# A change to a kernel

A Trainium2 kernel in raw Bass. Each change is traced through the code before it is run; then its result is given, and at the end why.

## The inputs

The reference program's inputs, by name, type and shape:

~~~text
x: float32 [16, 128, 128]
ctx_1024: float32 [16, 77, 128]
mask_BxS2_bf1: bool [16, 77]
g_xattn: float32 [2]
g_ffn: float32 [2]
L0_xattn_Wq: float32 [128, 16, 64]
L0_xattn_Wk: float32 [128, 16, 64]
L0_xattn_Wv: float32 [128, 16, 64]
L0_xattn_Wo: float32 [16, 64, 128]
L0_ffn_gate_w: float32 [128, 8]
L0_ffn_c_fc: float32 [8, 128, 512]
L0_ffn_fc_bias: float32 [8, 1, 512]
L0_ffn_c_proj: float32 [8, 512, 128]
L0_ffn_proj_bias: float32 [8, 1, 128]
L1_xattn_Wq: float32 [128, 128]
L1_xattn_bq: float32 [128]
L1_xattn_Wk: float32 [128, 128]
L1_xattn_bk: float32 [128]
L1_xattn_Wv: float32 [128, 128]
L1_xattn_bv: float32 [128]
L1_xattn_Wo: float32 [128, 128]
L1_xattn_bo: float32 [128]
L1_ffn_gate_w: float32 [16, 128]
L1_ffn_Wg: float32 [16, 256, 128]
L1_ffn_Wu: float32 [16, 256, 128]
L1_ffn_Wd: float32 [16, 128, 256]
L1_ffn_Ws_g: float32 [256, 128]
L1_ffn_Ws_u: float32 [256, 128]
L1_ffn_Ws_d: float32 [128, 256]
~~~

## The kernel

This version passes the check below. Parts that the changes do not touch are left out, as marked.

~~~python
from contextlib import ExitStack
import numpy as np
import concourse.bass as bass
from concourse import mybir
ALU = mybir.AluOpType
ACT = mybir.ActivationFunctionType
AX = mybir.AxisListType.X
F32 = mybir.dt.float32
BF16 = mybir.dt.bfloat16
U32 = mybir.dt.uint32
U8 = mybir.dt.uint8
P = 128
NB = 16
TK = 77
NH = 16
GH = 4
NG = NH // GH
D0 = 64
D1 = P // NH
BANK = 512
E0 = 8
F0 = 512
# ... lines 23 to 29 left out
KEY = 2 * NB * P
ROUND = 1.5 * 2.0 ** 30
MINUS = -10000.0
EPS = 1e-5
KM_CHUNKS = [(0, 6), (6, 5), (11, 5)]
STOP = 4
C_ID, C_TRI, C_HM, C_REV, C_IOTA, C_KEY, C_BLK, C_PI, C_MR, C_POW, C_END = np.cumsum([0, P, P, NH, E0, P, E0 * ST0, 2 * NB, 1, 1, 2])
# ... lines 37 to 49 left out
def ge(eng, sem, value):
    if isinstance(value, int) and value <= 0:
        return
    eng.wait_ge(sem, value)
def sweep(eng, n, step, width=2, head=None):
    head = head or width
    for r in range(head):
        step(r, r % width)
    with eng.Fori(0, (n - head) // width - 1) as i:
        for r in range(width):
            step(i * width + head + r, r)
    for r in range(width):
        step(n - width + r, r)
def is_last(b, n):
    return isinstance(b, int) and b == n - 1
def program(nc, x, ctxT, maskb, gates, consts, w0kq, w0v, w0o, gw0, fc0, fb0, pj0, pb0,
            w1q, w1k, w1v, w1o, b1q, b1k, b1v, b1o, gw1, wg1, wu1, wd1, wsg, wsu, wsd, out):
    xn_dram = nc.dram_tensor("normalised_rows", (NB * P, P), F32, kind="Internal").ap()
    y_dram = nc.dram_tensor("expert_results", (2 * NB * P, P), F32, kind="Internal").ap()
    with ExitStack() as stack:
        def sb(name, shape, dt=F32):
            return stack.enter_context(nc.sbuf_tensor(name, shape, dt))
        def sem(name):
            return stack.enter_context(nc.semaphore(name))
        bank = [stack.enter_context(nc.psum_tensor(f"bank{i}", [P, BANK], F32)) for i in range(8)]
        def part(big, start, shape):
            n = int(np.prod(shape))
            v = big[:, start:start + n]
            if len(shape) > 1:
                names = "abcd"[:len(shape)]
                v = v.rearrange(f"p ({' '.join(names)}) -> p {' '.join(names)}",
                                **{k: s for k, s in zip(names[1:], shape[1:])})
            return v, start + n
# ... lines 83 to 98 left out
        xq = sb("xq", [P, 2, P])
        xqT = sb("xqT", [P, 2, P])
        m_sb = sb("m_sb", [P, 2, P])
        big_a = sb("big_a", [P, NB * NH * TK])
# ... lines 103 to 167 left out
        xn4, o = part(big_a, o, (NB, P))
        xn4T, o = part(big_a, o, (NB, P))
        hot1, o = part(big_a, o, (NB, E1, CAP1))
        o1 = 0
# ... lines 172 to 185 left out
        owT, o3 = part(big_a, o3, (2, 2, P))
        eos, o3 = part(big_a, o3, (2, SLOTS1))
        eoT, o3 = part(big_a, o3, (2, 2, P))
        hss, o3 = part(big_a, o3, (2, F1))
        yo = xnT
        assert o <= NB * NH * TK and o1 <= after_attention1 and o2 <= NB * NH * (D0 + 1) and o3 <= after_attention1 + NB * P
        gw1s = sb("gw1s", [P, E1])
        mx1 = sb("mx1", [P, NB])
        sel1b = sb("sel1b", [P, NB, E1], BF16)
        top8 = sb("top8", [P, 2, 8])
        gw_of = [gw0s, gw1s]
        ne_of = [E0, E1]
        wss = sb("wss", [P, 3, F1])
        names = """x_in con_in gate_in ctx_in w0v_in w0o_in small_in pb_in mask_in w1_in consts_ready gate_ready
            ones_ready v0_ready pads_ready zero_dram wkq_in0 wkq_in1 wkq_in2 wkq_in3 m_ps m_ready km_ps km_dve
            v_ps v_act v_dve dve_chain pool_chain ln_var ln_std stats k1_ps k1_act k1_ready v1_ps v1_ready
            mask_ready lg_ready rank_in rank_ps ew_in ew_ready pos_ready key_ready dve_pos lo_ready hi_ready
            id_ps get_ready put_ready put_even put_odd y_in0 y_in1 y_in2 y_in3 fe_even fe_odd xe_even xe_odd
            t_ps t_ready up_ps up_ready dn_ps y_ready sc1_in sc1_exp sc1_ready st_ps st_sb sel_ready se_ps
            sel_rows pos_ps hot_ready xst_ready gt_ps gt_ready we_in ring_up ring_down gu_ps ge_ready h_ready
            eo_ps eo_ready ow_ready es_ready tt_ps tt_ready et_ready sgu_ps sg_act sg_out sh_ready fin_ps
            y_out_ready out_even out_odd""".split()
        S = {n: sem(n) for n in names}
        def attention_sems(k):
            names = """xs_ready xt_ps xnT_ready sc_ready max_ready sub_ready exp_ready
                pt_ps pT_ready po_ps rcp_ready on_ready ot_ps oT_ready wo_done x_ready
                bst_ready mv_ready root_steps rows_ready rowsT_ps rowsT_ready logits_ps"""
            names += (" q_ps qT_ready kb_ready rows_kept rowsT_kept sum_steps mv_in_ready" if k == 1
                      else " rows_even rows_odd")
            return {n: sem(f"a{k}_{n}") for n in names.split()}
        layers = [
            dict(k=0, dh=D0, nhalf=2, chunks=4, scale=D0 ** -0.5, sem=attention_sems(0), v=v0, wo=wo0, gate=0),
            dict(k=1, dh=D1, nhalf=1, chunks=1, scale=1.0, sem=attention_sems(1), v=v1, wo=w1[:, 3:4, :], gate=1),
        ]
        b_sc, b_pt, b_po, b_ot, b_y, b_xt = bank[0:2], bank[2:4], bank[4], bank[5], bank[6], bank[7]
        def attention_pe(pe, L):
            s, dh, k1 = L["sem"], L["dh"], L["k"] == 1
            def turn_x(b, p):
                pe.wait_ge(s["xs_ready"], b + 1)
                ge(pe, s["qT_ready"] if k1 else s["xnT_ready"], b)
                pe.transpose(b_xt[:, 0:P], xs[:, p, :], ident).then_inc(s["xt_ps"], 1)
            def queries(b, p):
                pe.wait_ge(s["xnT_ready"], b + 1)
                pe.matmul(b_xt[:, 0:P], w1[:, 0, :], xnT[:, p, :], start=True, stop=True).then_inc(s["q_ps"], 1)
            def scores(b, g, p):
                if g == 0:
                    pe.wait_ge(s["qT_ready"] if k1 else s["xnT_ready"], b + 1)
                    if k1:
                        pe.wait_ge(s["kb_ready"], b + 1)
                o = b_sc[g % 2][:, 0:GH * TK]
                if k1:
                    pe.matmul(o, qT[:, p, :], kbd[:, p, GH * g:GH * g + GH, :], start=True, stop=False)
                    pe.matmul(o.rearrange("p (h t) -> p h t", h=GH), ones[:, :],
                              mrow[:, b:b + 1, :].broadcast_to([P, GH, TK]) if isinstance(b, int)
                              else mrow[:, bass.ds(b, 1), :].broadcast_to([P, GH, TK]),
                              start=False, stop=True).then_inc(s["sc_ready"], 1)
                else:
                    pe.matmul(o, xnT[:, p, :], km[:, b, GH * g:GH * g + GH, :],
                              start=True, stop=True).then_inc(s["sc_ready"], 1)
            def turn_p(b, g):
                u = b * NG + g
                pe.wait_ge(s["exp_ready"], u + 1)
                ge(pe, s["pT_ready"], u - 1)
                for h in range(GH):
                    last = pe.transpose(b_pt[g % 2][0:TK, P * h:P * h + P], pr[:, g % 2, h, :], ident)
                last.then_inc(s["pt_ps"], 1)
            def values(b, g):
                u = b * NG + g
                pe.wait_ge(s["pT_ready"], u + 1)
                ge(pe, s["on_ready"], u)
                for h in range(GH):
                    last = pe.matmul(b_po[:, h * (dh + 1):(h + 1) * (dh + 1)], pT[:, g % 2, h, :],
                                     L["v"][:, b, GH * g + h, :], start=True, stop=True)
                last.then_inc(s["po_ps"], 1)
            nhalf, chunks = L["nhalf"], L["chunks"]
            def turn_o(b, p, hf):
                n = b * nhalf + hf
                pe.wait_ge(s["on_ready"], b * NG + (hf + 1) * (NG // nhalf))
                ge(pe, s["oT_ready"], n)
                for c in range(chunks):
                    at = P * (hf * chunks + c)
                    last = pe.transpose(b_ot[:, P * c:P * c + P], on[:, p, at:at + P], ident)
                last.then_inc(s["ot_ps"], 1)
            def project(b, hf):
                n = b * nhalf + hf
                pe.wait_ge(s["oT_ready"], n + 1)
                if hf == 0:
                    ge(pe, s["x_ready"], b)
                for c in range(chunks):
                    last = pe.matmul(b_y[:, 0:P], oT[:, hf, P * c:P * c + P], L["wo"][:, hf * chunks + c, :],
                                     start=(hf == 0 and c == 0), stop=(hf == nhalf - 1 and c == chunks - 1))
                last.then_inc(s["wo_done"], 1)
            ne = ne_of[L["k"]]
            def turn_rows(b, p):
                pe.wait_ge(s["rows_ready"], b + 1)
                ge(pe, s["rowsT_ready"], b)
                pe.transpose(b_xt[:, P:2 * P], xq[:, p, :], ident).then_inc(s["rowsT_ps"], 1)
            def gate_logits(b, p):
                pe.wait_ge(s["rowsT_ready"], b + 1)
                at = 2 * P + b * ne
                o = b_xt[:, at:at + ne] if isinstance(b, int) else b_xt[:, bass.ds(at, ne)]
                pe.matmul(o, xqT[:, p, :], gw_of[L["k"]][:, :], start=True, stop=True).then_inc(s["logits_ps"], 1)
            turn_x(0, 0)
            if k1:
                queries(0, 0)
            scores(0, 0, 0)
            scores(0, 1, 0)
            def batch(b, p):
                first, last, early = isinstance(b, int) and b == 0, is_last(b, NB), isinstance(b, int) and b < 2
                for g in range(NG):
                    turn_p(b, g)
                    if g < NG - 2:
                        scores(b, g + 2, p)
                    elif not last:
                        scores(b + 1, g + 2 - NG, 1 - p)
                    if not last and g == 0:
                        turn_x(b + 1, 1 - p)
                    if not last and k1 and g == 1:
                        queries(b + 1, 1 - p)
                    if not first and g == 0 and nhalf == 2:
                        turn_o(b - 1, 1 - p, 0)
                    if not first and g == 1:
                        turn_o(b - 1, 1 - p, nhalf - 1)
                    if not early and g == 3:
                        turn_rows(b - 2, p)
                    if g > 0:
                        values(b, g - 1)
                    elif not first:
                        values(b - 1, NG - 1)
                    if not first and g == 1 and nhalf == 2:
                        project(b - 1, 0)
                    if not first and g == 2:
                        project(b - 1, nhalf - 1)
                    if not early and g == 3:
                        gate_logits(b - 2, p)
            sweep(pe, NB, batch, head=4)
            values(NB - 1, NG - 1)
            for hf in range(nhalf):
                turn_o(NB - 1, 1, hf)
                project(NB - 1, hf)
                if hf == nhalf - 1:
                    turn_rows(NB - 2, 0)
                    gate_logits(NB - 2, 0)
            turn_rows(NB - 1, 1)
            gate_logits(NB - 1, 1)
        def attention_dve(dve, L):
            s, dh, k1, nhalf = L["sem"], L["dh"], L["k"] == 1, L["nhalf"]
            def stage(b, p):
                ge(dve, s["xt_ps"], b - 1)
                if k1:
                    dve.wait_ge(s["root_steps"], b * 6 + 6)
                    nc.vector.tensor_scalar(xs[:, p, :], xr[:, b, :], mv[:, p, 1, 0:1], vr[:, p, 2, 1:2],
                                            ALU.subtract, ALU.mult).then_inc(s["xs_ready"], 1)
                    return
                nc.vector.tensor_scalar(xs[:, p, :], xr[:, b, :], mean[:, b:b + 1] if isinstance(b, int) else mean[:, bass.ds(b, 1)],
                                        rstd[:, b:b + 1] if isinstance(b, int) else rstd[:, bass.ds(b, 1)],
                                        ALU.subtract, ALU.mult).then_inc(s["xs_ready"], 1)
            def softmax_in(b, g):
                u = b * NG + g
                dve.wait_ge(s["sc_ready"], u + 1)
                ge(dve, s["sub_ready"], u - 1)
                sc = b_sc[g % 2][:, 0:GH * TK].rearrange("p (h t) -> p h t", h=GH)
                nc.vector.tensor_reduce(nmx[:, g % 2, :], sc, AX, ALU.max, negate=True).then_inc(s["max_ready"], 1)
                dve.wait_ge(s["max_ready"], u + 1)
                ge(dve, s["pt_ps"], u - 1)
                nc.vector.tensor_tensor(pr[:, g % 2, :, :], sc,
                                        nmx[:, g % 2, :].unsqueeze(2).broadcast_to([P, GH, TK]),
                                        ALU.add).then_inc(s["sub_ready"], 1)
            def normalise(b, g, p):
                u = b * NG + g
                dve.wait_ge(s["po_ps"], u + 1)
                ge(dve, s["on_ready"], u - 1)
                po = b_po[:, 0:GH * (dh + 1)].rearrange("p (h d) -> p h d", h=GH)
                nc.vector.reciprocal(rs[:, g % 2, :], po[:, :, dh]).then_inc(s["rcp_ready"], 1)
                dve.wait_ge(s["rcp_ready"], u + 1)
                if g == 0:
                    ge(dve, s["ot_ps"], (b - 1) * nhalf)
                o = on[:, p, GH * g * dh:GH * (g + 1) * dh].rearrange("p (h d) -> p h d", h=GH)
                nc.vector.tensor_tensor(o, po[:, :, 0:dh], rs[:, g % 2, :].unsqueeze(2).broadcast_to([P, GH, dh]),
                                        ALU.mult).then_inc(s["on_ready"], 1)
            def residual(b):
                dve.wait_ge(s["wo_done"], (b + 1) * nhalf)
                gt = gate_t[:, L["gate"]:L["gate"] + 1]
                if k1:
                    ge(dve, s["x_ready"], b)
                    nc.vector.scalar_tensor_tensor(ytmp[:, :], b_y[:, 0:P], gt, gbo[:, :], ALU.mult,
                                                   ALU.add).then_inc(S["dve_chain"], 1)
                    chain[0] += 1
                    dve.wait_ge(S["dve_chain"], chain_at(b))
                    nc.vector.tensor_tensor(xr[:, b, :], ytmp[:, :], xr[:, b, :], ALU.add).then_inc(s["x_ready"], 1)
                else:
                    nc.vector.scalar_tensor_tensor(xr[:, b, :], b_y[:, 0:P], gt, xr[:, b, :], ALU.mult,
                                                   ALU.add).then_inc(s["x_ready"], 1)
            def stats_of(b, p):
                dve.wait_ge(s["x_ready"], b + 1)
                ge(dve, s["mv_ready"], b - 1)
                nc.vector.bn_stats(bst[:, p, :], xr[:, b, :]).then_inc(s["bst_ready"], 1)
                dve.wait_ge(s["bst_ready"], b + 1)
                ge(dve, s["rows_ready"], b - 1)
                nc.vector.bn_aggr(mv[:, p, 0, :], bst[:, p, :]).then_inc(s["mv_ready"], 1)
            def rows_of(b, p):
                dve.wait_ge(s["root_steps"], (b + 4 if k1 else b) * 6 + 6)
                ge(dve, s["rowsT_ps"], b - 1)
                if k1:
                    ge(dve, s["rows_kept"], b - 1)
                else:
                    ge(dve, s["rows_odd" if p else "rows_even"], (b - p) * 8)
                nc.vector.tensor_scalar(xq[:, p, :], xr[:, b, :], mv[:, p, 0, 0:1], vr[:, p, 2, 0:1],
                                        ALU.subtract, ALU.mult).then_inc(s["rows_ready"], 1)
            def combine(b, p):
                if isinstance(b, int):
                    w = [wt0[:, k, b:b + 1] for k in range(2)]
                else:
                    w = [wt0[:, k, bass.ds(b, 1)] for k in range(2)]
                nc.vector.scalar_tensor_tensor(xr[:, b, :], yt[:, 0, b, :], w[0], xr[:, b, :],
                                               ALU.mult, ALU.add).then_inc(s["sum_steps"], 1)
                dve.wait_ge(s["sum_steps"], b * 3 + 1)
                nc.vector.scalar_tensor_tensor(xr[:, b, :], yt[:, 1, b, :], w[1], xr[:, b, :],
                                               ALU.mult, ALU.add).then_inc(s["sum_steps"], 1)
                dve.wait_ge(s["sum_steps"], b * 3 + 2)
                ge(dve, s["mv_in_ready"], b - 1)
                nc.vector.bn_stats(bst_in[:, p, :], xr[:, b, :]).then_inc(s["sum_steps"], 1)
                dve.wait_ge(s["sum_steps"], b * 3 + 3)
                ge(dve, s["xs_ready"], b - 1)
                nc.vector.bn_aggr(mv[:, p, 1, :], bst_in[:, p, :]).then_inc(s["mv_in_ready"], 1)
            base = chain[0]
            def chain_at(b):
                return b + (base + 1)
            if k1:
                dve.wait_ge(S["y_in0"], 32)
                combine(0, 0)
                combine(1, 1)
            stage(0, 0)
            def batch(b, p):
                first, last, early = isinstance(b, int) and b == 0, is_last(b, NB), isinstance(b, int) and b < 2
                for g in range(NG):
                    softmax_in(b, g)
                    if g == 0 and not last:
                        stage(b + 1, 1 - p)
                    if k1 and g == 0 and not (isinstance(b, int) and b + 2 >= NB):
                        combine(b + 2, p)
                    if k1 and g == 3 and isinstance(b, int) and b == 1:
                        for q in range(1, 4):
                            dve.wait_ge(S[f"y_in{q}"], 32)
                    if g == 3:
                        normalise(b, 0, p)
                    elif not first:
                        normalise(b - 1, g + 1, 1 - p)
                    if g == 1 and not early:
                        residual(b - 2)
                        stats_of(b - 2, p)
                    if g == 3 and not early:
                        rows_of(b - 2, p)
            sweep(dve, NB, batch, head=4)
            residual(NB - 2)
            stats_of(NB - 2, 0)
            for g in range(1, NG):
                normalise(NB - 1, g, 1)
            rows_of(NB - 2, 0)
            residual(NB - 1)
            stats_of(NB - 1, 1)
            rows_of(NB - 1, 1)
            chain[0] = base + (NB if k1 else 0)
        def attention_act(act, L):
            s, k1, nhalf, chunks = L["sem"], L["k"] == 1, L["nhalf"], L["chunks"]
            def x_out(b, p):
                act.wait_ge(s["xt_ps"], b + 1)
                if k1:
                    ge(act, s["q_ps"], b - 1)
                else:
                    ge(act, s["sc_ready"], (b - 1) * NG)
                nc.scalar.activation(xnT[:, p, :], b_xt[:, 0:P], ACT.Copy).then_inc(s["xnT_ready"], 1)
            def q_out(b, p):
                act.wait_ge(s["q_ps"], b + 1)
                ge(act, s["sc_ready"], (b - 1) * NG)
                nc.scalar.activation(qT[:, p, :], b_xt[:, 0:P], ACT.Identity, bias=bq1[:, :],
                                     scale=D1 ** -0.5).then_inc(s["qT_ready"], 1)
            def o_out(b, hf):
                n = b * nhalf + hf
                act.wait_ge(s["ot_ps"], n + 1)
                if nhalf == 2:
                    ge(act, s["wo_done"], n - 1)
                else:
                    ge(act, s["wo_done"], n)
                nc.scalar.activation(oT[:, hf, 0:P * chunks], b_ot[:, 0:P * chunks],
                                     ACT.Copy).then_inc(s["oT_ready"], 1)
            def rows_out(b, p):
                act.wait_ge(s["rowsT_ps"], b + 1)
                ge(act, s["rowsT_kept"] if k1 else s["logits_ps"], b - 1)
                nc.scalar.activation(xqT[:, p, :], b_xt[:, P:2 * P], ACT.Copy).then_inc(s["rowsT_ready"], 1)
            x_out(0, 0)
            if k1:
                q_out(0, 0)
            def exponentials(b, g):
                act.wait_ge(s["sub_ready"], b * NG + g + 1)
                nc.scalar.activation(pr[:, g % 2, :, :], pr[:, g % 2, :, :], ACT.Exp,
                                     scale=L["scale"]).then_inc(s["exp_ready"], 1)
            exponentials(0, 0)
            exponentials(0, 1)
            def batch(b, p):
                first, last, early = isinstance(b, int) and b == 0, is_last(b, NB), isinstance(b, int) and b < 2
                for g in range(NG):
                    u = b * NG + g
                    act.wait_ge(s["pt_ps"], u + 1)
                    ge(act, s["po_ps"], u - 1)
                    nc.scalar.activation(pT[0:TK, g % 2, :, :],
                                         b_pt[g % 2][0:TK, :].rearrange("p (h q) -> p h q", h=GH),
                                         ACT.Copy).then_inc(s["pT_ready"], 1)
                    if not last and g == 0:
                        x_out(b + 1, 1 - p)
                    if not last and k1 and g == 1:
                        q_out(b + 1, 1 - p)
                    if not first and g == 0 and nhalf == 2:
                        o_out(b - 1, 0)
                    if not first and g == 1:
                        o_out(b - 1, nhalf - 1)
                    if not early and g == 3:
                        rows_out(b - 2, p)
                    if g < NG - 2:
                        exponentials(b, g + 2)
                    elif not last:
                        exponentials(b + 1, g + 2 - NG)
            sweep(act, NB, batch, head=4)
            for hf in range(nhalf):
                o_out(NB - 1, hf)
            for b in (NB - 2, NB - 1):
                rows_out(b, b % 2)
        def roots(pool, j, p, steps, k0, k1):
            g, n = nc.gpsimd, j * 6
            var, y, r = (vr[:, p, i, k0:k1] for i in range(3))
            g.tensor_scalar(var, mv[:, p, k0:k1, 1], EPS, None, ALU.add).then_inc(steps, 1)
            pool.wait_ge(steps, n + 1)
            g.tensor_tensor(y, var, con[:, C_POW:C_POW + k1 - k0], ALU.pow).then_inc(steps, 1)
            pool.wait_ge(steps, n + 2)
            g.tensor_tensor(r, y, y, ALU.mult).then_inc(steps, 1)
            pool.wait_ge(steps, n + 3)
            g.tensor_tensor(r, r, var, ALU.mult).then_inc(steps, 1)
            pool.wait_ge(steps, n + 4)
            g.tensor_scalar(r, r, -0.5, 1.5, ALU.mult, ALU.add).then_inc(steps, 1)
            pool.wait_ge(steps, n + 5)
            g.tensor_tensor(r, r, y, ALU.mult).then_inc(steps, 1)
        chain = [0]
        def link(dve, ins):
            chain[0] += 1
            ins.then_inc(S["dve_chain"], 1)
            dve.wait_ge(S["dve_chain"], chain[0])
        ln_turn = [0]
        def layer_norm(dve):
            ln_turn[0] += 1
            me, mo, cve, cvo = (st[:, :, i] for i in (1, 4, 2, 5))
            sm, df, cv, var = (lnw[:, i, :] for i in range(4))
            v = nc.vector
            dve.wait_ge(S["stats"], NB * ln_turn[0])
            link(dve, v.tensor_tensor(sm, me, mo, ALU.add))
            link(dve, v.tensor_tensor(df, me, mo, ALU.subtract))
            link(dve, v.tensor_tensor(cv, cve, cvo, ALU.add))
            link(dve, v.tensor_scalar(mean[:, :], sm, 0.5, None, ALU.mult))
            link(dve, v.tensor_tensor(df, df, df, ALU.mult))
            link(dve, v.scalar_tensor_tensor(cv, df, P / 4.0, cv, ALU.mult, ALU.add))
            v.tensor_scalar(var, cv, 1.0 / P, EPS, ALU.mult, ALU.add).then_inc(S["ln_var"], 1)
            dve.wait_ge(S["ln_std"], ln_turn[0])
            rough, sq = lnw[:, 5, :], lnw[:, 0, :]
            link(dve, v.reciprocal(rough, lnw[:, 4, :]))
            link(dve, v.tensor_tensor(sq, rough, rough, ALU.mult))
            link(dve, v.tensor_tensor(sq, sq, var, ALU.mult))
            link(dve, v.tensor_scalar(sq, sq, -0.5, 1.5, ALU.mult, ALU.add))
            link(dve, v.tensor_tensor(rstd[:, :], sq, rough, ALU.mult))
        def layer_norm_root(act, n):
            act.wait_ge(S["ln_var"], n)
            nc.scalar.activation(lnw[:, 4, :], lnw[:, 3, :], ACT.Sqrt).then_inc(S["ln_std"], 1)
        block = stack.enter_context(nc.Block())
        @block.sync
        def _(sp):
            sp.wait_ge(S["pads_ready"], 1)
            def head(h, p):
                ge(sp, S["m_ps"], h - 3)
                sp.dma_start(wkq[0:D0, p, :, :], w0kq[h]).then_inc(S[f"wkq_in{p}"], 16)
                if isinstance(h, int) and h == 0:
                    sp.dma_start(ctx_sb[:, :], ctxT).then_inc(S["ctx_in"], 16)
                if isinstance(h, int) and h == 3:
                    sp.dma_start(wv0[:, :], w0v).then_inc(S["w0v_in"], 16)
                    sp.dma_start(xr[:, :, :], x.rearrange("(b p) d -> p b d", p=P)).then_inc(S["x_in"], 16)
                    sp.dma_start(con[:, :], consts).then_inc(S["con_in"], 16)
                    sp.dma_start(gate_raw[:, :], gates.rearrange("(o g) -> o g", o=1).broadcast_to([P, 4])).then_inc(S["gate_in"], 16)
            sweep(sp, NH, head, 4)
            sp.dma_start(wo0[:, :, :], w0o.rearrange("(c p) d -> p c d", p=P)).then_inc(S["w0o_in"], 16)
# ... lines 572 to 585 left out
                def rows_to_dram(b, p):
                    sp.wait_ge(layers[0]["sem"]["rows_ready"], b + 1)
                    sp.dma_start(xn_dram.rearrange("(b p) d -> b p d", p=P)[b], xq[:, p, :]
                                 ).then_inc(layers[0]["sem"]["rows_odd" if p else "rows_even"], 16)
                sweep(sp, NB, rows_to_dram)
                sp.dma_start(pb0s[:, :, :], pb0.rearrange("(o e) d -> o e d", o=1).broadcast_to([P, E0, P])).then_inc(S["pb_in"], 16)
                def expert(e, p):
                    ge(sp, S["dn_ps"], (e - 1) * 2)
                    sp.dma_start(fbr[:, p, :], fb0[e]).then_inc(S["fe_odd" if p else "fe_even"], 16)
                    sp.dma_start(fc[:, p, :], fc0[e]).then_inc(S["fe_odd" if p else "fe_even"], 16)
                    sp.dma_start(pj[:, p, :, :], pj0[e].rearrange("(c p) d -> p c d", p=P)).then_inc(S["fe_odd" if p else "fe_even"], 16)
                sweep(sp, E0, expert)
                sp.wait_ge(S["put_even"], 16 * ST0 * E0 // 2)
                sp.wait_ge(S["put_odd"], 16 * ST0 * E0 // 2)
                for q in range(4):
                    for k in range(2):
                        sp.dma_start(yt[:, k, 4 * q:4 * q + 4, :],
                                     y_dram.rearrange("(k b p) d -> k p b d", k=2, p=P)[k][:, 4 * q:4 * q + 4, :]
                                     ).then_inc(S[f"y_in{q}"], 16)
            if STOP >= 4:
                sp.dma_start(wexp[:, :, 0, :], wg1.rearrange("e p f -> p e f")).then_inc(S["we_in"], 16)
                sp.dma_start(wexp[:, :, 1, :], wu1.rearrange("e p f -> p e f")).then_inc(S["we_in"], 16)
                for c in range(F1 // P):
                    sp.dma_start(wexp[:, :, 2, P * c:P * c + P], wd1[:, P * c:P * c + P, :].rearrange("e p d -> p e d")
                                 ).then_inc(S["we_in"], 16)
                def put_out(b, p):
                    sp.wait_ge(S["y_out_ready"], b + 1)
                    sp.dma_start(out.rearrange("(b p) d -> b p d", p=P)[b], yo[:, p, :]).then_inc(S["out_odd" if p else "out_even"], 16)
                sweep(sp, NB, put_out)
                sp.wait_ge(S["out_even"], 16 * NB // 2)
                sp.wait_ge(S["out_odd"], 16 * NB // 2)
            else:
                if STOP == 1:
                    sp.wait_ge(layers[0]["sem"]["rows_ready"], NB)
                if STOP == 3:
                    sp.wait_ge(layers[1]["sem"]["rows_ready"], NB)
                sp.dma_start(out.rearrange("(b p) d -> p b d", p=P), xr[:, :, :]).then_inc(S["out_even"], 16)
                sp.wait_ge(S["out_even"], 16)
        @block.gpsimd
        def _(pool):
            g = nc.gpsimd
            g.memset(pT[:, :, :, :], 0.0).then_inc(S["pads_ready"], 1)
            g.memset(ones[:, :], 1.0).then_inc(S["ones_ready"], 1)
            g.memset(big_b[:, :], 0.0).then_inc(S["v0_ready"], 1)
            pool.wait_ge(S["v0_ready"], 1)
            pool.dma_start(y_dram.rearrange("(p k) d -> p (k d)", p=P), big_b[:, 0:2 * NB * P]).then_inc(S["zero_dram"], 16)
            pool.wait_ge(S["zero_dram"], 16)
            g.memset(v0[:, :, :, D0:D0 + 1], 1.0).then_inc(S["v0_ready"], 1)
            pool.wait_ge(S["con_in"], 16)
            s0 = layers[0]["sem"]
            def root0(b, p):
                pool.wait_ge(s0["mv_ready"], b + 1)
                ge(pool, s0["rows_ready"], b - 1)
                roots(pool, b, p, s0["root_steps"], 0, 1)
            sweep(pool, NB, root0)
            if STOP >= 2:
                pool.wait_ge(layers[0]["sem"]["sc_ready"], NB * NG)
                g.memset(v1[:, :, :, :], 0.0).then_inc(S["pool_chain"], 1)
                pool.wait_ge(S["pool_chain"], 1)
                g.memset(v1[:, :, :, D1:D1 + 1], 1.0).then_inc(S["pool_chain"], 1)
                pool.wait_ge(S["key_ready"], 1)
                g.tensor_tensor(in_tile[:, 1, :, :], in_tile[:, 0, :, :],
                                con[:, C_BLK:C_PI].unsqueeze(2).broadcast_to([P, 2 * NB, TILES0]),
                                ALU.mult).then_inc(S["hi_ready"], 1)
                def rows_in(e):
                    if e >= 2:
                        pool.wait_ge(S["t_ps"], e - 1)
                    for t in range(ST0):
                        n = e * ST0 + t
                        pool.indirect_dma_start(xe[:, e % 2, t, :], None, xn_dram,
                                                bass.IndirectOffsetOnAxis(ap=idx_get[:, n:n + 1], axis=0),
                                                bounds_check=NB * P - 1, oob_is_err=False
                                                ).then_inc(S["xe_odd" if e % 2 else "xe_even"], 16)
                def results_out(e):
                    pool.wait_ge(S["y_ready"], e * 2 + 2)
                    for t in range(ST0):
                        n = e * ST0 + t
                        pool.indirect_dma_start(y_dram, bass.IndirectOffsetOnAxis(ap=idx_put[:, n:n + 1], axis=0),
                                                ye[:, e % 2, t, :], None, bounds_check=2 * NB * P - 1,
                                                oob_is_err=False).then_inc(S["put_odd" if e % 2 else "put_even"], 16)
                pool.wait_ge(layers[0]["sem"]["rows_even"], 8 * NB)
                pool.wait_ge(layers[0]["sem"]["rows_odd"], 8 * NB)
                pool.wait_ge(S["get_ready"], 1)
                for e in range(3):
                    rows_in(e)
                pool.wait_ge(S["put_ready"], 1)
                for e in range(E0):
                    results_out(e)
                    if e + 3 < E0:
                        rows_in(e + 3)
            if STOP >= 3:
                s = layers[1]["sem"]
                pool.wait_ge(S["k1_ready"], 1)
                def keys(b, p):
                    ge(pool, s["sc_ready"], (b - 1) * NG)
                    kb = kT1[:, b:b + 1, :] if isinstance(b, int) else kT1[:, bass.ds(b, 1), :]
                    g.tensor_tensor(kbd[:, p, :, :], kb.broadcast_to([P, NH, TK]),
                                    con[:, C_HM:C_REV].unsqueeze(2).broadcast_to([P, NH, TK]),
                                    ALU.mult).then_inc(s["kb_ready"], 1)
                def keep(b, p):
                    pool.wait_ge(s["rows_ready"], b + 1)
                    g.tensor_copy(xn4[:, b, :], xq[:, p, :]).then_inc(s["rows_kept"], 1)
                    pool.wait_ge(s["rowsT_ready"], b + 1)
                    g.tensor_copy(xn4T[:, b, :], xqT[:, p, :]).then_inc(s["rowsT_kept"], 1)
                def root1(j, p):
                    k0 = 1 if isinstance(j, int) and j < 4 else 0
                    k1 = 1 if isinstance(j, int) and j >= NB else 2
                    if k1 == 2:
                        pool.wait_ge(s["mv_in_ready"], j + 1)
                        ge(pool, s["xs_ready"], j - 1)
                    if k0 == 0:
                        pool.wait_ge(s["mv_ready"], j - 3)
                        ge(pool, s["rows_ready"], j - 5)
                    roots(pool, j, p, s["root_steps"], k0, k1)
                root1(0, 0)
                keys(0, 0)
                root1(1, 1)
                def batch(b, p):
                    if not is_last(b, NB):
                        keys(b + 1, 1 - p)
                    root1(b + 2, p)
                    if not (isinstance(b, int) and b < 2):
                        keep(b - 2, p)
                sweep(pool, NB, batch, head=4)
                for b in (NB, NB + 1):
                    root1(b + 2, b % 2)
                    keep(b - 2, b % 2)
            if STOP >= 4:
                for n in range(8):
                    pool.wait_ge(S["sg_act"], 2 * n + 2)
                    g.tensor_tensor(hsall[:, n % 2, BANK * (n // 2):BANK * (n // 2 + 1)], g1[:, n % 2, :], h1[:, n % 2, :],
                                    ALU.mult).then_inc(S["sg_out"], 1)
                pool.wait_ge(S["we_in"], 16 * 4)
                def weights(e, p):
                    ge(pool, S["eo_ps"], e - 1)
                    g.tensor_copy(ring[:, p, 2, :], wexp[:, e, 2, :]).then_inc(S["ring_down"], 1)
                sweep(pool, E1, weights)
                pool.wait_ge(S["eo_ready"], E1)
                def results(b, p):
                    ge(pool, S["tt_ps"], b - 1)
                    g.tensor_copy(eos[:, p, :], eo1[:, b, :, :].rearrange("p e c -> p (e c)")).then_inc(S["es_ready"], 1)
                sweep(pool, NB, results)
        @block.scalar
        def _(act):
            a = nc.scalar
            def m_out(h, p):
                act.wait_ge(S["m_ps"], h + 1)
                ge(act, S["km_ps"], (h - 1) * 3)
                a.activation(m_sb[:, p, :], bank[p][:, 0:P], ACT.Copy).then_inc(S["m_ready"], 1)
            m_out(0, 0)
            def head(h, p):
                if not is_last(h, NH):
                    m_out(h + 1, 1 - p)
            sweep(act, NH, head)
            layer_norm_root(act, 1)
            act.wait_ge(S["gate_in"], 16)
            a.activation(gate_t[:, :], gate_raw[:, :], ACT.Tanh).then_inc(S["gate_ready"], 1)
            act.wait_ge(S["v0_ready"], 2)
            for b in range(NB):
                act.wait_ge(S["v_ps"], 2 * b + 2)
                a.activation(v0[0:TK, b, 8:16, 0:D0], bank[(2 * b + 1) % 8][0:TK, :].rearrange("p (h d) -> p h d", h=8),
                             ACT.Copy).then_inc(S["v_act"], 1)
            attention_act(act, layers[0])
            if STOP >= 2:
                act.wait_ge(S["ew_in"], 1)
                a.activation(ew[:, 1, :], ew[:, 0, :], ACT.Exp).then_inc(S["ew_ready"], 1)
                act.wait_ge(S["w1_in"], 16 * 8)
                for c, (b0, nb) in enumerate(KM_CHUNKS):
                    act.wait_ge(S["k1_ps"], c + 1)
                    a.activation(kT1[:, b0:b0 + nb, :], bank[4 + c][:, 0:nb * TK].rearrange("p (b t) -> p b t", b=nb),
                                 ACT.Identity, bias=b1[:, 1:2]).then_inc(S["k1_act"], 1)
                act.wait_ge(S["key_ready"], 1)
                a.activation(in_tile[:, 2, :, :], in_tile[:, 0, :, :], ACT.Copy,
                             scale=con[:, C_PI:C_PI + 1]).then_inc(S["lo_ready"], 1)
                def expert(e, p):
                    act.wait_ge(S["fe_odd" if p else "fe_even"], (e - p) * 24 + 48)
                    for n in range(8):
                        act.wait_ge(S["up_ps"], e * 8 + n + 1)
                        if n == 0:
                            ge(act, S["dn_ps"], (e - 1) * 2)
                        c, w = n // 2, n % 2
                        a.activation(hT[:, p, c, 320 * w:320 * w + 320], bank[2 + n % 4][:, 0:320], ACT.Gelu,
                                     bias=fbr[:, p, c:c + 1]).then_inc(S["up_ready"], 1)
                act.wait_ge(S["small_in"], 16 * 5)
                sweep(act, E0, expert)
            if STOP >= 3:
                attention_act(act, layers[1])
            if STOP >= 4:
                act.wait_ge(S["sc1_in"], 1)
                a.activation(sc1[:, :, :], sc1[:, :, :], ACT.Exp).then_inc(S["sc1_exp"], 1)
                act.wait_ge(S["st_ps"], 1)
                a.activation(sT[:, :, :], bank[3][:, 0:2 * P].rearrange("p (k t) -> p k t", k=2),
                             ACT.Copy).then_inc(S["st_sb"], 1)
                def shared_act(n):
                    act.wait_ge(S["sgu_ps"], n + 1)
                    ge(act, S["sg_out"], n - 1)
                    a.activation(g1[:, n % 2, :], bank[0 if n % 2 else 6][:, :], ACT.Gelu).then_inc(S["sg_act"], 1)
                    a.activation(h1[:, n % 2, :], bank[1 if n % 2 else 7][:, :], ACT.Copy).then_inc(S["sg_act"], 1)
                for n in range(4):
                    shared_act(n)
                for b in range(NB):
                    act.wait_ge(S["gt_ps"], b + 1)
                    a.activation(xt1[:, :, b, :], bank[2 + b % 2][:, 0:SLOTS1].rearrange("p (e c) -> p e c", e=E1),
                                 ACT.Copy).then_inc(S["gt_ready"], 1)
                    if b % 4 == 1:
                        shared_act(4 + b // 4)
                act.wait_ge(S["sg_out"], 8)
                def expert1(e, p):
                    act.wait_ge(S["gu_ps"], e + 1)
                    ge(act, S["h_ready"], e - 1)
                    a.activation(g1[:, p, :], bank[p][:, :], ACT.Gelu).then_inc(S["ge_ready"], 1)
                sweep(act, E1, expert1)
                def batch1(b, p):
                    act.wait_ge(S["tt_ps"], b + 1)
                    ge(act, S["fin_ps"], b - 1)
                    a.activation(eoT[:, p, :, :], bank[2 + p][:, 0:2 * P].rearrange("p (k d) -> p k d", k=2),
                                 ACT.Copy).then_inc(S["et_ready"], 1)
                    hb = hsall.rearrange("p c (b t) -> p b c t", b=NB)
                    hb = hb[:, b:b + 1, :, :] if isinstance(b, int) else hb[:, bass.ds(b, 1), :, :]
                    a.activation(hss[:, p, :].rearrange("p (o c t) -> p o c t", o=1, c=F1 // P), hb,
                                 ACT.Copy).then_inc(S["sh_ready"], 1)
                sweep(act, NB, batch1)
        @block.vector
        def _(dve):
            v = nc.vector
            def head(h, p):
                for c, (b0, nb) in enumerate(KM_CHUNKS):
                    dve.wait_ge(S["km_ps"], h * 3 + c + 1)
                    v.tensor_copy(km[:, b0:b0 + nb, h, :], bank[2 + 3 * p + c][:, 0:nb * TK].rearrange("p (b t) -> p b t", b=nb)
                                  ).then_inc(S["km_dve"], 1)
# ... lines 816 to 829 left out
            if STOP >= 2:
                def wide(a, n=NB):
                    return a.unsqueeze(2).broadcast_to([P, n, E0])
                def row(a, n=NB):
                    return con[:, a:a + E0].unsqueeze(1).broadcast_to([P, n, E0])
                dve.wait_ge(layers[0]["sem"]["logits_ps"], NB)
                v.tensor_copy(lg[:, :, :], b_xt[:, 2 * P:2 * P + NB * E0].rearrange("p (b e) -> p b e", b=NB)
                              ).then_inc(S["lg_ready"], 1)
                dve.wait_ge(S["lg_ready"], 1)
# ... lines 839 to 917 left out
                def turned(e, p):
                    dve.wait_ge(S["t_ps"], e + 1)
                    ge(dve, S["up_ps"], (e - 1) * 8)
                    v.tensor_copy(xeT[:, p, 0:BANK], bank[0][:, :]).then_inc(S["t_ready"], 1)
                    v.tensor_copy(xeT[:, p, BANK:CAP0], bank[1][:, 0:P]).then_inc(S["t_ready"], 1)
# ... lines 923 to 939 left out
            if STOP >= 4:
                dve.wait_ge(layers[1]["sem"]["logits_ps"], NB)
                lp = b_xt[:, 2 * P:2 * P + NB * E1].rearrange("p (b e) -> p b e", b=NB)
                link(dve, v.tensor_reduce(mx1[:, :], lp, AX, ALU.max, negate=True))
                v.tensor_tensor(sc1[:, :, :], lp, mx1[:, :].unsqueeze(2).broadcast_to([P, NB, E1]),
# ... lines 945 to 975 left out
                def weights_up(e, p):
                    ge(dve, S["gu_ps"], e - 1)
                    v.tensor_copy(ring[:, p, 0:2, :], wexp[:, e, 0:2, :]).then_inc(S["ring_up"], 1)
                weights_up(0, 0)
                weights_up(1, 1)
                def expert1(e, p):
                    dve.wait_ge(S["ge_ready"], e + 1)
                    ge(dve, S["eo_ps"], e - 1)
                    v.tensor_tensor(h1[:, p, :], g1[:, p, :], bank[2 + p][:, :], ALU.mult).then_inc(S["h_ready"], 1)
                    if not (isinstance(e, int) and e + 2 >= E1):
                        weights_up(e + 2, p)
                    dve.wait_ge(S["eo_ps"], e + 1)
                    v.tensor_copy(eo1[:, :, e, :], bank[4 + p][:, 0:SLOTS1].rearrange("p (b c) -> p b c", b=NB)
                                  ).then_inc(S["eo_ready"], 1)
                sweep(dve, E1, expert1)
                dve.wait_ge(S["hot_ready"], NB)
                def weigh(b, p):
                    ge(dve, S["tt_ps"], b - 1)
                    wb = w1t[:, b:b + 1, :] if isinstance(b, int) else w1t[:, bass.ds(b, 1), :]
                    v.tensor_tensor(ows[:, p, :].rearrange("p (e c) -> p e c", e=E1), hot1[:, b, :, :],
                                    wb.rearrange("p o e -> p (o e)").unsqueeze(2).broadcast_to([P, E1, CAP1]),
                                    ALU.mult).then_inc(S["ow_ready"], 1)
                weigh(0, 0)
                weigh(1, 1)
                def finish(b, p):
                    dve.wait_ge(S["fin_ps"], b + 1)
                    ge(dve, S["out_odd" if p else "out_even"], (b - p) * 8)
                    v.scalar_tensor_tensor(yo[:, p, :], bank[4 + p][:, 0:P], gate_t[:, 3:4], xr[:, b, :],
                                           ALU.mult, ALU.add).then_inc(S["y_out_ready"], 1)
                def batch1(b, p):
                    dve.wait_ge(S["tt_ps"], b + 1)
                    ge(dve, S["fin_ps"], b - 1)
                    v.tensor_copy(owT[:, p, :, :], bank[p][:, 0:2 * P].rearrange("p (k d) -> p k d", k=2)
                                  ).then_inc(S["tt_ready"], 1)
                    if not (isinstance(b, int) and b + 2 >= NB):
                        weigh(b + 2, p)
                    if not (isinstance(b, int) and b == 0):
                        finish(b - 1, 1 - p)
# ... lines 1014 to 1016 left out
        def _(pe):
            def fold(h, p, r):
                pe.wait_ge(S[f"wkq_in{r}"], (h - r) * 4 + 16)
                ge(pe, S["m_ready"], h - 1)
                pe.matmul(bank[p][:, 0:P], wkq[:, r, 0, :], wkq[:, r, 1, :], start=True, stop=True).then_inc(S["m_ps"], 1)
            def keys(h, p):
                pe.wait_ge(S["m_ready"], h + 1)
                ge(pe, S["km_dve"], (h - 1) * 3)
                for c, (b0, nb) in enumerate(KM_CHUNKS):
                    pe.matmul(bank[2 + 3 * p + c][:, 0:nb * TK], m_sb[:, p, :], ctx_sb[:, b0 * TK:(b0 + nb) * TK],
                              start=True, stop=True).then_inc(S["km_ps"], 1)
            pe.wait_ge(S["ctx_in"], 16)
            fold(0, 0, 0)
            def head(h, r):
                if not is_last(h, NH):
                    fold(h + 1, 1 - r % 2, (r + 1) % 4)
                keys(h, r % 2)
# ... lines 1034 to 1085 left out
                def turn(e, p):
                    pe.wait_ge(S["xe_odd" if p else "xe_even"], (e - p) * (8 * ST0) + 16 * ST0)
                    ge(pe, S["t_ready"], e * 2)
                    for k in range(ST0):
                        last = pe.transpose(bank[k // 4][:, P * (k % 4):P * (k % 4) + P], xe[:, p, k, :], ident)
                    last.then_inc(S["t_ps"], 1)
# ... lines 1092 to 1121 left out
            if STOP >= 4:
                s1 = layers[1]["sem"]
                pe.wait_ge(s1["sub_ready"], NB * NG)
                pe.wait_ge(s1["pT_ready"], NB * NG)
                pe.wait_ge(s1["rowsT_kept"], NB)
                pe.wait_ge(s1["x_ready"], NB)
                def shared_up(n):
                    ge(pe, S["sg_act"], 2 * (n - 1))
                    for k in range(2):
                        last = pe.matmul(bank[k if n % 2 else 6 + k][:, :], wss[:, k, P * (n % 2):P * (n % 2) + P],
                                         xn4T[:, 4 * (n // 2):4 * (n // 2) + 4, :], start=True, stop=True)
                    last.then_inc(S["sgu_ps"], 1)
                pe.wait_ge(S["sc1_in"], 1)
# ... lines 1135 to 1160 left out
                def up(e, p):
                    pe.wait_ge(S["ring_up"], e + 1)
                    ge(pe, S["h_ready"], e - 1)
                    xe_ = xt1[:, e, :, :].rearrange("p b c -> p (b c)")
                    for k in range(2):
                        for c in range(F1 // P):
                            last = pe.matmul(bank[2 * k + p][:, SLOTS1 * c:SLOTS1 * (c + 1)],
                                             ring[:, p, k, P * c:P * c + P], xe_, start=True, stop=True)
                    last.then_inc(S["gu_ps"], 1)
                def down(e, p):
                    pe.wait_ge(S["ring_down"], e + 1)
                    pe.wait_ge(S["h_ready"], e + 1)
                    ge(pe, S["eo_ready"], e - 1)
                    for c in range(F1 // P):
                        last = pe.matmul(bank[4 + p][:, 0:SLOTS1], ring[:, p, 2, P * c:P * c + P], h1[:, p, SLOTS1 * c:SLOTS1 * (c + 1)],
                                         start=(c == 0), stop=(c == F1 // P - 1))
                    last.then_inc(S["eo_ps"], 1)
                up(0, 0)
                def expert1(e, p):
                    if not is_last(e, E1):
                        up(e + 1, 1 - p)
                    down(e, p)
                sweep(pe, E1, expert1)
                pe.wait_ge(S["eo_ready"], E1)
                def batch1(b, p):
                    pe.wait_ge(S["ow_ready"], b + 1)
                    pe.wait_ge(S["es_ready"], b + 1)
                    ge(pe, S["tt_ready"], b - 1)
                    ge(pe, S["et_ready"], b - 1)
                    for r in range(2):
                        pe.transpose(bank[p][:, P * r:P * r + P], ows[:, p, P * r:P * r + P], ident)
                        last = pe.transpose(bank[2 + p][:, P * r:P * r + P], eos[:, p, P * r:P * r + P], ident)
                    last.then_inc(S["tt_ps"], 1)
                def combine(b, p):
                    pe.wait_ge(S["tt_ready"], b + 1)
                    pe.wait_ge(S["et_ready"], b + 1)
                    ge(pe, S["y_out_ready"], b - 1)
                    y = bank[4 + p][:, 0:P]
                    for r in range(2):
                        pe.matmul(y, owT[:, p, r, :], eoT[:, p, r, :], start=(r == 0), stop=False)
                    pe.wait_ge(S["sh_ready"], b + 1)
                    for c in range(F1 // P):
                        last = pe.matmul(y, hss[:, p, P * c:P * c + P], wss[:, 2, P * c:P * c + P], start=False,
                                         stop=(c == F1 // P - 1))
                    last.then_inc(S["fin_ps"], 1)
                batch1(0, 0)
                def turn1(b, p):
                    if not is_last(b, NB):
                        batch1(b + 1, 1 - p)
                    combine(b, p)
                sweep(pe, NB, turn1)
def kernel(**inputs):
# ... lines 1213 to 1238 left out
    aps = {n: nc.dram_tensor(n, v.shape, mybir.dt.from_np(v.dtype), kind="ExternalInput").ap()
           for n, v in arrays.items()}
    aps["out"] = nc.dram_tensor("out", (NB * P, P), F32, kind="ExternalOutput").ap()
# ... lines 1242 to 1245 left out
~~~

## The check

Each version is built for the chip and then run in the instruction-level simulator with its race detector on. The run must end, and the outputs must be finite and agree with the reference within bounds. A version can fail by a data race, a semaphore race, a deadlock, NaN or inf, wrong values, a read of memory that it has not written, or a refusal by the build. The simulator fills memory that was never written with NaN and refuses most reads of bytes that still belong to an earlier tile.

## Change 1, to the kernel above

~~~diff
--- before.py
+++ after.py
@@ -278,7 +278,7 @@
             ne = ne_of[L["k"]]
             def turn_rows(b, p):
                 pe.wait_ge(s["rows_ready"], b + 1)
-                ge(pe, s["rowsT_ready"], b)
+                ge(pe, s["rowsT_kept" if k1 else "rowsT_ready"], b)
                 pe.transpose(b_xt[:, P:2 * P], xq[:, p, :], ident).then_inc(s["rowsT_ps"], 1)
             def gate_logits(b, p):
                 pe.wait_ge(s["rowsT_ready"], b + 1)
@@ -471,8 +471,10 @@
                                      ACT.Copy).then_inc(s["oT_ready"], 1)
             def rows_out(b, p):
                 act.wait_ge(s["rowsT_ps"], b + 1)
-                ge(act, s["rowsT_kept"] if k1 else s["logits_ps"], b - 1)
+                ge(act, s["logits_ps"], b - 1)
                 nc.scalar.activation(xqT[:, p, :], b_xt[:, P:2 * P], ACT.Copy).then_inc(s["rowsT_ready"], 1)
+                if k1:
+                    nc.scalar.activation(xn4T[:, b, :], b_xt[:, P:2 * P], ACT.Copy).then_inc(s["rowsT_kept"], 1)
             x_out(0, 0)
             if k1:
                 q_out(0, 0)
@@ -685,8 +687,6 @@
                 def keep(b, p):
                     pool.wait_ge(s["rows_ready"], b + 1)
                     g.tensor_copy(xn4[:, b, :], xq[:, p, :]).then_inc(s["rows_kept"], 1)
-                    pool.wait_ge(s["rowsT_ready"], b + 1)
-                    g.tensor_copy(xn4T[:, b, :], xqT[:, p, :]).then_inc(s["rowsT_kept"], 1)
                 def root1(j, p):
                     k0 = 1 if isinstance(j, int) and j < 4 else 0
                     k1 = 1 if isinstance(j, int) and j >= NB else 2
~~~

### Trace

1. The hunks.
- Hunk 1, `turn_rows` on PE: for layer 1, the wait before the transpose into `b_xt[:, P:2*P]` (bank 7) moves from `rowsT_ready >= b` to `rowsT_kept >= b`.
- Hunk 2, `rows_out` on ACT: the wait guarding `xqT[:, p, :]` becomes `logits_ps >= b-1` in both layers. Layer 1 gains a second Copy from `b_xt[:, P:2*P]` into `xn4T[:, b, :]` (part of `big_a`), incrementing `rowsT_kept`.
- Hunk 3, `keep` on Pool: the wait on `rowsT_ready` and the copy `xqT` to `xn4T` are removed.

2. Layer 0 has `k1` false, so both waits resolve to the old names and nothing is added.

3. Slot reuse of `xqT`. `rows_out(b)` overwrites slot p, last read by `gate_logits(b-2)`, whose increment brings `logits_ps` to b-1. For b=2 the wait is 1, for b=15 it is 14. Pool no longer reads `xqT`, so that wait covers the only reader.

4. The next transpose against the new read. `turn_rows(b)` waits `rowsT_kept >= b`, reached by the new copy of b-1: b=1 needs 1, b=15 needs 15. No cycle forms, since that copy needs only `rowsT_ps >= b` and `logits_ps >= b-2`, both from earlier PE instructions. The counter has one producer and ends at 16, which meets `pe.wait_ge(s1["rowsT_kept"], NB)` before `shared_up`.

5. Operands. ACT reads fp32 PSUM and writes an fp32 [128,128] SBUF slice, which is legal. In the loop the index is a register expression; DVE writes `xr[:, b, :]` and Pool wrote this same slice that way. The source bytes are written by the transpose behind `act.wait_ge(s["rowsT_ps"], b + 1)`.

6. Bank 7 has other writers. `gate_logits` does `pe.wait_ge(s["rowsT_ready"], b + 1)` and then a matmul into `b_xt[:, at:at + ne]` with `at = 2*P + b*ne`, all 128 partitions of bank 7. `rowsT_ready` rises on the first copy. The new copy is the next ACT instruction and reads columns 128 to 255 of the same bank. Is the matmul kept apart from it?

7. First trip: batch 2, g=3, row block 0. PE runs `turn_rows(0)` (`rowsT_ps`=1), `values(2, 2)`, then `gate_logits(0)`. The waits after that transpose are `pT_ready >= 11`, `on_ready >= 10` and `rowsT_ready >= 1`. ACT at g=3 runs the `pT` copy (`pT_ready`=12), the `xqT` copy (`rowsT_ready`=1), then the new copy. `pT_ready` 11 precedes all of these. `on_ready` 10 comes from `normalise(2, 1)`, which DVE runs at batch 3, g=0, after `softmax_in(3, 0)` and `stage(4)`.

8. Does that DVE chain depend on the new copy? `softmax_in(3, 0)` waits `sc_ready >= 13`, from `scores(3, 0)` at PE batch 2, g=2, and `pt_ps >= 11`. `stage(4)` waits `xt_ps >= 3` and `root_steps >= 30`, which Pool produces in batch 2. `normalise(2, 1)` waits `po_ps >= 10`, from `values(2, 1)` at g=2. None passes through an ACT instruction after the `xqT` copy. So the matmul into columns 256 onward may run while ACT reads columns 128 to 255. In the other direction the new copy is covered by `rowsT_ps >= b+1` and `logits_ps >= b-1`, which reach only PE instructions ahead of `gate_logits(b)`.

9. The columns are disjoint. The Trainium skill, "PSUM — Partial Sum Buffer", states that a TensorE write and a ScalarE read on one bank and quadrant collide even at disjoint columns, and that guarding goes by bank, not address. In the passing version the only ACT read in `rows_out` finished before `rowsT_ready` released the matmul. The new read lies after that release.

10. Further trips. For row block 7 the matmul waits `rowsT_ready >= 8` only; in the epilogue `gate_logits(15, 1)` follows `turn_rows(15, 1)` with only `rowsT_ready >= 16` between, and it is released just as the new copy can start. The following `turn_x(b+1)` into columns 0 to 127 comes after `turn_p` waits for `exp_ready` from an exponential queued behind the new copy, and that increment closes the pair.

11. The removed Pool wait on `rowsT_ready` guarded only the removed copy; `roots` and `keys` carry their own waits. Earlier users of the `xn4T` bytes in `big_a` include lines left out, so that hazard is not judged; the write still comes after `rowsT_ready` b+1 in ACT's order.

12. Weighing. No deadlock, semaphore miscount or build refusal was found. The new ACT read of bank 7 and the `gate_logits` write of bank 7 have no ordering on any of the 16 layer-1 trips, the first at row block 0. The values themselves would be right if the bank conflict went unflagged. The forecast is a data race in the form of a PSUM bank conflict.

Verdict before the run: it fails with a data race (chance of passing: 22 in 100).

### Result

The version failed with a data race.

~~~text
PsumBankConflict: PSUM bank conflict (core 0): PE WRITE(bank7) and the earlier Activation READ(bank7) both use PSUM bank 7, partitions 0-31, and nothing orders them: the earlier instruction is Activation instruction #332 and engine PE is only synchronized with Activation instructions through #331.
Prior Instruction I-1700 : ACT Activation out=[dt.float32@big_a_set+13376:[[19712, 128], [1, 128]]] in=[dt.float32@bank7_set+128:[[512, 128], [1, 128]], 0, 1, 0] func=ActivationFunctionType.Copy  update:S[a1_rowsT_kept]++1
Current Instruction I-5868 :  PE Matmult wait:S[a1_rowsT_ready]>=1 out=[dt.float32@bank7_set+256:[[512, 128], [1, 16]]] in=[dt.float32@gw1s_set:[[16, 128], [1, 16]], dt.float32@xqT_set:[[256, 128], [1, 128]]] start_tensor_calc=True stop_tensor_calc=True tile_size=(128, 128) tile_position=(0, 0)  update:S[a1_logits_ps]++1
~~~

## Trying a fix

Steps 6 to 9 found it: Activation #332 is the `xn4T` copy, and the matmul's `a1_rowsT_ready` >= 1 reaches only #331. `gate_logits` must also wait for `rowsT_kept`. That counter no longer carries Pool's last `xn4` copies, so the patch also waits for `rows_kept`, in case stage 4 needs it.

~~~diff
--- before.py
+++ after.py
@@ -283,4 +283,6 @@
             def gate_logits(b, p):
                 pe.wait_ge(s["rowsT_ready"], b + 1)
+                if k1:
+                    pe.wait_ge(s["rowsT_kept"], b + 1)
                 at = 2 * P + b * ne
                 o = b_xt[:, at:at + ne] if isinstance(b, int) else b_xt[:, bass.ds(at, ne)]
@@ -1125,4 +1127,5 @@
                 pe.wait_ge(s1["pT_ready"], NB * NG)
                 pe.wait_ge(s1["rowsT_kept"], NB)
+                pe.wait_ge(s1["rows_kept"], NB)
                 pe.wait_ge(s1["x_ready"], NB)
                 def shared_up(n):
~~~

Each layer-1 gate matmul now follows both ACT reads of its row block. The new copy needs only `rowsT_ps` b+1 and the ACT work before it, so no cycle forms, and `rows_kept` ends at 16 from Pool work that needs no stage 4 instruction. Later PE writes to bank 7 follow the same wait. The remaining risk is a left-out user of the `big_a` bytes that relied on Pool's old order; it looks small. Chance of passing: 90 in 100.

The patched version passed the check.

The pass confirms that waiting on `rowsT_kept` orders both bank reads before the gate matmul; it was not run on a chip. The patch cures the fault, giving up overlap with the `xn4T` copy and, by the `rows_kept` wait, with Pool's last `xn4` copies. For the `rows_kept` wait, "stage 4 needs" guesses at left-out readers of `xn4`. Placing the `xn4T` copy before the `xqT` copy would let the old `rowsT_ready` wait cover both (not run).

## Why change 1 failed

The rule is that two engines must not use one PSUM bank and quadrant unordered, even at disjoint columns, as the Trainium skill, "PSUM — Partial Sum Buffer", states. Before the change, the `xqT` copy was the only bank 7 read in `rows_out`, so its own increment sufficed. A chip would be harmed whenever the two overlap: the page reports `PSUM_COLLISION` (status 1004) and mostly wrong data for the colliding reader, here `xn4T`.

The trace in hindsight. Steps 6 and 9 decided it; the counts in steps 7 and 8 hold.

Step 10 is false in "an exponential queued behind the new copy". `turn_p(3, 0)` waits `exp_ready >= 13`, raised by `exponentials(3, 0)` at ACT batch 2, g=2, ahead of `rows_out(0)` at g=3. So `turn_x(4)` was also unordered against the new copy (not run); the patched version closes that pair, since `gate_logits(0)` now waits on `rowsT_kept` ahead of it in PE order.

Step 12 is false for a chip in "values themselves would be right": colliding reads mostly return wrong data.

Step 7 omits `combine(5, 1)`, whose waits are all DVE's own. Step 11 left the reuse of the `xn4T` bytes to left-out lines; the patched version's pass settles it for the simulator only. It also passed over what else the old counter did: raised by Pool, `rowsT_kept` at 16 told PE that Pool's `xn4` copies were done as well. Whether any left-out reader depended on that, the printed lines and the run do not show.

To carry over. When a second PSUM read is added behind an instruction whose semaphore releases TensorE, list every later access by another engine to that bank and quadrant, at any column, and check that each is ordered after the last read. When a counter moves to another engine, also list what its old producer's order covered.
